# A change to a kernel

A Trainium2 kernel in raw Bass. Each change is traced through the code before it is run; then its result is given, and at the end why.

## The kernel

This version passes the check below. Parts that the changes do not touch are left out, as marked.

~~~python
import math
from contextlib import ExitStack
import numpy as np
import concourse.bass as bass
from concourse import mybir
F32 = mybir.dt.float32
BF16 = mybir.dt.bfloat16
ALU = mybir.AluOpType
ACT = mybir.ActivationFunctionType
AX = mybir.AxisListType
P = 128
D = 128
T = 512
NC = T // P
# ... lines 15 to 19 left out
class Chain:
    def __init__(self, eng, sem):
        self.eng, self.sem, self.n = eng, sem, 0
    def restart(self):
        self.eng.sem_clear(self.sem)
        self.n = 0
    def __call__(self, ins):
        self.n += 1
        ins.then_inc(self.sem, 1)
        self.eng.wait_ge(self.sem, self.n)
class Rows:
    def __init__(self, nc, ctx, tag, x_dram):
        def sb(name, shape, dt=F32):
            return ctx.enter_context(nc.sbuf_tensor(f"{tag}_{name}", shape, dt))
        def sem(name):
            return nc.alloc_semaphore(f"{tag}_{name}")
        self.nc = nc
        self.x_dram = x_dram.rearrange("b (c p) d -> b p c d", p=P)
# ... lines 38 to 44 left out
        self.xT = sb("xT", [D, T])
# ... lines 46 to 51 left out
        self.xn_turned = sem("xn_turned")
        self.xT_ready = sem("xT_ready")
    def load(self, sp, b, at):
        sp.wait_ge(self.x_free, b + 1)
        sp.dma_start(self.x[:], self.x_dram[at]).then_inc(self.x_loaded, 16)
    def before_loop(self, dve):
        dve.memset(self.half[:], -0.5).then_inc(self.half_ready, 1)
        dve.memset(self.stats[:], 0.0).then_inc(self.x_free, 1)
    def root(self, pool, b):
        pool.wait_ge(self.half_ready, 1)
        pool.wait_ge(self.var_ready, b + 1)
        pool.tensor_tensor(self.rstd[:], self.var_eps[:], self.half[:], ALU.pow).then_inc(self.rstd_ready, 1)
    def moments_of(self, dve, chain, b):
        dve.wait_ge(self.x_loaded, b * 16 + 16)
        for c in range(NC):
            last = dve.bn_stats(self.stats[:, c, :], self.x[:, c, :])
        chain(last)
        for c in range(NC):
            last = dve.bn_aggr(self.moments[:, c, :], self.stats[:, c, :])
        chain(last)
        dve.tensor_scalar(self.var_eps[:], self.moments[:, :, 1], EPS, None, ALU.add).then_inc(self.var_ready, 1)
    def normalise(self, dve, b):
        dve.wait_ge(self.rstd_ready, b + 1)
        for c in range(NC):
            last = dve.tensor_scalar(self.xn[:, c, :], self.x[:, c, :], self.moments[:, c, 0:1],
                                     self.rstd[:, c:c + 1], ALU.subtract, ALU.mult)
            last.then_inc(self.xn_ready, 1)
        dve.wait_ge(self.xn_ready, b * NC + NC)
        dve.sem_inc(self.x_free, 1)
    def turn(self, pe, bank, ident, b):
        pe.wait_ge(self.xn_ready, b * NC + NC)
        for c in range(NC):
            last = pe.transpose(bank[:, c * P:(c + 1) * P], self.xn[:, c, :], ident[:])
        last.then_inc(self.xn_turned, 1)
# ... lines 86 to 94 left out
        def sb(name, shape, dt=F32):
            return ctx.enter_context(nc.sbuf_tensor(f"{tag}_{name}", shape, dt))
        def sem(name):
            return nc.alloc_semaphore(f"{tag}_{name}")
        def ps(name):
            return ctx.enter_context(nc.psum_tensor(f"{tag}_{name}_ps", [P, 512], F32))
        rows = Rows(nc, ctx, tag, x_dram)
        ident = sb("ident", [P, P])
# ... lines 103 to 139 left out
        a_ps = ps("a")
        b_ps = a_ps if causal else ps("b")
        q_ps, k_ps = (scores_ps[0], scores_ps[1]) if causal else (b_ps, a_ps)
        weights = sem("weights")
# ... lines 144 to 163 left out
        dve_chain = sem("dve_chain")
        loads = [(ident[:], dram["ident"])]
# ... lines 166 to 183 left out
        block = ctx.enter_context(nc.Block())
        @block.sync
        def _(sp):
            for dst, src in loads:
                sp.dma_start(dst, src).then_inc(weights, 16)
            rows.load(sp, 0, 0)
            with sp.Fori(0, batches) as b:
                rows.load(sp, b + 1, (b + 1) % batches)
                sp.wait_ge(s_ready, b + 1)
                sp.dma_start(s_rows[b], s_out[:]).then_inc(s_stored, 16)
                sp.wait_ge(s_stored, b * 16 + 16)
                sp.sem_inc(s_free, 1)
# ... lines 196 to 495 left out
def mixed_attention_phase(nc, dram, tag, x_dram, s_dram, batches):
# ... lines 497 to 503 left out
    with nc.cleanup_on_exit(), ExitStack() as ctx:
        def sb(name, shape, dt=F32):
            return ctx.enter_context(nc.sbuf_tensor(f"{tag}_{name}", shape, dt))
        def sem(name):
            return nc.alloc_semaphore(f"{tag}_{name}")
        def ps(name):
            return ctx.enter_context(nc.psum_tensor(f"{tag}_{name}_ps", [P, 512], F32))
        rows = Rows(nc, ctx, tag, x_dram)
        ident = sb("ident", [P, P])
# ... lines 513 to 533 left out
        weights = sem("weights")
# ... lines 535 to 544 left out
        dve_chain = sem("dve_chain")
        loads = [(ident[:], dram["ident"]), (w_in[:], dram["L2_w_in"]), (w_out[:], dram["L2_WoutT"]),
# ... lines 547 to 555 left out
        block = ctx.enter_context(nc.Block())
        @block.sync
        def _(sp):
            for dst, src in loads:
                sp.dma_start(dst, src).then_inc(weights, 16)
            rows.load(sp, 0, 0)
            def store(b):
                sp.wait_ge(s_ready, b + 2)
                sp.dma_start(s_rows[b], s_out[:]).then_inc(s_stored, 16)
                sp.wait_ge(s_stored, b * 16 + 16)
                sp.sem_inc(s_free, 1)
            with sp.Fori(0, batches - 1) as b:
                rows.load(sp, b + 1, b + 1)
                store(b)
            store(batches - 1)
        @block.gpsimd
        def _(pool):
# ... lines 573 to 607 left out
            def body(b, last):
                mix_q(b, 2)
                if not last:
                    rows.root(pool, b + 1)
                mix_q(b, 3)
                if not last:
                    mix_q(b + 1, 0)
                    mix_v(b + 1, 0)
                    mix_q(b + 1, 1)
                    for g in range(1, NG):
                        mix_v(b + 1, g)
# ... lines 619 to 622 left out
        def _(act):
# ... lines 624 to 650 left out
            def body(b, last):
                for n in range(PV_LAG, U + 1):
                    step(b, n)
                    if n == TURN + 1 and not last:
                        copies(b + 1)
                if not last:
                    for n in range(PV_LAG):
                        step(b + 1, n)
                keep_oT(b)
# ... lines 660 to 663 left out
        def _(dve):
# ... lines 665 to 729 left out
            def body(b, last):
# ... lines 731 to 754 left out
        def _(pe):
            pe.wait_ge(weights, 16 * len(loads))
            def turn(b):
                pe.wait_ge(rows.xn_ready, b * NC + NC)
                for c in range(NC):
                    last = pe.transpose(p_ps[2][:, c * P:(c + 1) * P], rows.xn[:, c, :], ident[:])
                last.then_inc(rows.xn_turned, 1)
# ... lines 762 to 812 left out
            def body(b, last):
# ... lines 814 to 831 left out
            with pe.Fori(0, batches - 1) as b:
                body(b, False)
            body(batches - 1, True)
class Gate:
    def __init__(self, nc, ctx, tag, x_dram, s_dram, out_dram):
        def sb(name):
            return ctx.enter_context(nc.sbuf_tensor(f"{tag}_{name}", [P, NC, D], F32))
        def sem(name):
            return nc.alloc_semaphore(f"{tag}_{name}")
        self.x_rows, self.s_rows, self.out_rows = (
            a.rearrange("b (c p) d -> b p c d", p=P) for a in (x_dram, s_dram, out_dram))
# ... lines 843 to 850 stand in the diff
    def load(self, sp, b):
# ... lines 852 to 874 stand in the diff
        dve.wait_ge(self.out_full, b + 1)
        dve.sem_inc(self.free, 1)
    def before_loop(self, pool):
        pool.sem_inc(self.free, 1)
        pool.sem_inc(self.out_free, 1)
    def store(self, sp, b):
        sp.wait_ge(self.out_full, b + 1)
        sp.dma_start(self.out_rows[b], self.out[:]).then_inc(self.stored, 16)
        sp.wait_ge(self.stored, b * 16 + 16)
        sp.sem_inc(self.out_free, 1)
def experts_phase(nc, dram, tag, kind, x_dram, s_dram, out_dram, batches):
    E = 8
    capacity, lora, top1 = kind == "capacity", kind == "lora", kind == "top1"
    I = {"capacity": 256, "lora": 64, "top1": 512}[kind]
    PAIR = max(1, P // I)
    K = max(1, I // P)
    G = E // PAIR
    CAPACITY = NB * T // E
    GR = 16
    with nc.cleanup_on_exit(), ExitStack() as ctx:
        def sb(name, shape, dt=F32):
            return ctx.enter_context(nc.sbuf_tensor(f"{tag}_{name}", shape, dt))
        def sem(name):
            return nc.alloc_semaphore(f"{tag}_{name}")
        def ps(name):
            return ctx.enter_context(nc.psum_tensor(f"{tag}_{name}_ps", [P, 512], F32))
        rows = Rows(nc, ctx, tag, x_dram)
        gate = Gate(nc, ctx, tag, x_dram, s_dram, out_dram)
        ident = sb("ident", [P, P])
        rank = sb("rank", [P, NC, E])
        w_gate = sb("w_gate", [D, GR if top1 else E])
        w1 = sb("w1", [D, G * K, P])
        w2 = sb("w2", [P, E * K, D])
        hidden = sb("hidden", [P, 2, K, T])
        logits = sb("logits", [P, NC, E])
        eq = sb("eq", [P, NC, E])
        first = sb("first", [P, NC, E])
        second = sb("second", [P, NC, E])
        top = sb("top", [P, NC])
        top_rank = sb("top_rank", [P, NC])
        top2 = sb("top2", [P, NC])
        diff = sb("diff", [P, NC, E] if top1 else [P, NC])
        weight = sb("weight", [P, NC])
        weight2 = sb("weight2", [P, NC])
        gates = sb("gates", [P, NC, E])
        gates_now = sb("gates_now", [P, NC, E])
        xT_next = sb("xT_next", [D, T])
        gatesT = sb("gatesT", [E, T])
        if capacity:
            picked, zeros, count = sb("picked", [E, T]), sb("zeros", [E, T]), sb("count", [E, T])
            carry = sb("carry", [E, 1])
            capped = sb("capped", [P, NC, E])
        if lora:
            b_gate = sb("b_gate", [P, E])
# ... lines 929 to 936 left out
        hidden_ps = [ps("hidden0"), ps("hidden1")]
        y_ps = [ps("y0"), ps("y1")]
        a_ps, router_ps, gatesT_ps, extra_ps = ps("a"), ps("router"), ps("gatesT"), ps("extra")
        weights = sem("weights")
# ... lines 941 to 943 left out
        logits_done = sem("logits_done")
        diff_ready, weight_ready = sem("diff_ready"), sem("weight_ready")
        gates_ready = sem("gates_ready")
        gates_turned, gatesT_ready = sem("gates_turned"), sem("gatesT_ready")
        back_turned = sem("back_turned")
        bias_done = sem("bias_done")
        hidden_done, hidden_ready = sem("hidden_done"), sem("hidden_ready")
        y_done, y_taken = sem("y_done"), sem("y_taken")
        dve_chain = sem("dve_chain")
        pre = {"capacity": "L0", "lora": "L2f", "top1": "L3f"}[kind]
        loads = [(ident[:], dram["ident"]), (rank[:], dram["rank"]), (w_gate[:], dram[f"{pre}_w_gate"]),
# ... lines 955 to 961 left out
        block = ctx.enter_context(nc.Block())
        @block.sync
        def _(sp):
            for dst, src in loads:
                sp.dma_start(dst, src).then_inc(weights, 16)
            rows.load(sp, 0, 0)
            with sp.Fori(0, batches) as b:
                gate.load(sp, b)
                rows.load(sp, b + 1, (b + 1) % batches)
                gate.store(sp, b)
        @block.gpsimd
        def _(pool):
            gate.before_loop(pool)
            if top1:
                pool.wait_ge(gate_weights, 2)
                pool.tensor_tensor(wg_norm[:], wg_norm[:], wg_half[:], ALU.pow).then_inc(gate_weights, 1)
            rows.root(pool, 0)
            with pool.Fori(0, batches) as b:
                rows.root(pool, b + 1)
        @block.scalar
        def _(act):
            act.wait_ge(weights, 16 * len(loads))
            if top1:
                act.wait_ge(gate_weights, 5)
                act.activation(wg_unitT[:], a_ps[0:GR, 0:E], ACT.Copy).then_inc(gate_weights, 1)
            def keep_next(r):
                act.wait_ge(rows.xn_turned, r + 1)
                act.activation(xT_next[:], a_ps[:], ACT.Copy).then_inc(next_ready, 1)
            def keep_reduced(r):
                act.wait_ge(reduced_done, r + 1)
                act.activation(reducedT[:], gatesT_ps[0:GR, :], ACT.Copy).then_inc(reduced_ready, 1)
            def exp_diff(r):
                act.wait_ge(diff_ready, r + 1)
                act.activation(diff[:], diff[:], ACT.Exp).then_inc(weight_ready, 1)
# ... lines 996 to 1000 left out
            with act.Fori(0, batches) as b:
                for g in range(G):
                    if g >= 2:
                        act.wait_ge(y_done, b * E + (g - 1) * PAIR)
                    for k in range(K):
                        n = g * K + k
                        act.wait_ge(hidden_done, b * G * K + (n + 1))
                        bias = b1[:, n:n + 1] if top1 else 0.0
                        act.activation(hidden[:, g % 2, k, :], hidden_ps[n % 2][:], act_fn,
                                       bias=bias).then_inc(hidden_ready, 1)
                    if g == TURN // PAIR + 1:
                        keep_next(b + 1)
                    if top1 and g == TURN + 2:
# ... lines 1014 to 1020 stand in the diff
            rows.before_loop(dve)
            dve.wait_ge(weights, 16 * len(loads))
            if capacity:
                dve.memset(zeros[:], 0.0)
                chain(dve.memset(carry[:], 0.0))
            if top1:
                chain(dve.tensor_tensor(wg_sq[:], wg[:], wg[:], ALU.mult))
                dve.memset(wg_half[:], 0.5).then_inc(gate_weights, 1)
                dve.tensor_reduce(wg_norm[:], wg_sq[:], AX.X, ALU.add).then_inc(gate_weights, 1)
# ... lines 1030 to 1033 left out
            def wide(a):
                return a[:].unsqueeze(2).to_broadcast([P, NC, E])
            def one_hot(dst, top_value):
                chain(dve.tensor_reduce(top_value[:], logits[:], AX.X, ALU.max))
                chain(dve.tensor_tensor(eq[:], logits[:], wide(top_value), ALU.is_equal))
                chain(dve.tensor_tensor(eq[:], eq[:], rank[:], ALU.mult))
                chain(dve.tensor_reduce(top_rank[:], eq[:], AX.X, ALU.max))
                chain(dve.tensor_tensor(dst[:], eq[:], wide(top_rank), ALU.is_equal))
            def route_first(r):
                dve.wait_ge(logits_done, r + 1)
# ... lines 1044 to 1049 left out
            def route_second(r):
                if top1:
                    dve.tensor_tensor(diff[:], logits[:], wide(top), ALU.subtract).then_inc(diff_ready, 1)
                else:
                    chain(dve.scalar_tensor_tensor(logits[:], first[:], -3.0e38, logits[:], ALU.mult, ALU.add))
                    one_hot(second, top2)
                    dve.tensor_tensor(diff[:], top2[:], top[:], ALU.subtract).then_inc(diff_ready, 1)
            def weigh(r):
                dve.wait_ge(weight_ready, r + 1)
                if top1:
                    chain(dve.tensor_reduce(weight[:], diff[:], AX.X, ALU.add))
                    chain(dve.reciprocal(weight[:], weight[:]))
                    dve.tensor_tensor(gates[:], first[:], wide(weight), ALU.mult).then_inc(gates_ready, 1)
                else:
                    chain(dve.tensor_scalar(weight[:], diff[:], 1.0, None, ALU.add))
                    chain(dve.reciprocal(weight[:], weight[:]))
                    if lora:
                        chain(dve.tensor_scalar(weight[:], weight[:], 2.0, None, ALU.mult))
                    chain(dve.tensor_tensor(weight2[:], diff[:], weight[:], ALU.mult))
                    dve.tensor_tensor(first[:], first[:], wide(weight), ALU.mult)
                    chain(dve.tensor_tensor(second[:], second[:], wide(weight2), ALU.mult))
                    dve.tensor_tensor(gates[:], first[:], second[:], ALU.add).then_inc(gates_ready, 1)
                dve.wait_ge(gates_ready, r + 1)
            def turned_gates(r):
                if not lora:
                    dve.wait_ge(gates_turned, r + 1)
                if capacity:
# ... lines 1077 to 1082 left out
                    dve.sem_inc(gatesT_ready, 1)
                if top1:
                    dve.tensor_copy(gatesT[:], gatesT_ps[0:E, :]).then_inc(gatesT_ready, 1)
            rows.moments_of(dve, chain, 0)
            rows.normalise(dve, 0)
            dve.sem_inc(y_taken, 2)
# ... lines 1089 to 1124 left out
        def _(pe):
            pe.wait_ge(weights, 16 * len(loads))
            if top1:
                pe.wait_ge(gate_weights, 4)
                pe.transpose(a_ps[0:GR, 0:E], wg_unit[:], ident[0:E, 0:E]).then_inc(gate_weights, 1)
                pe.wait_ge(gate_weights, 6)
            def reduce_rows(r):
                pe.wait_ge(next_ready, r + 1)
                pe.matmul(gatesT_ps[0:GR, :], w_gate[:], xT_next[:], start=True, stop=True).then_inc(reduced_done, 1)
            def router(r):
                pe.wait_ge(reduced_ready if top1 else next_ready, r + 1)
                for c in range(NC):
                    lhsT = (reducedT if top1 else xT_next)[:, c * P:(c + 1) * P]
                    last = pe.matmul(router_ps[:, c * E:(c + 1) * E], lhsT, (wg_unitT if top1 else w_gate)[:],
                                     start=True, stop=True)
                last.then_inc(logits_done, 1)
            def turn_gates(r):
                pe.wait_ge(gates_ready, r + 1)
                for c in range(NC):
                    last = pe.transpose(gatesT_ps[0:E, c * P:(c + 1) * P], gates[:, c, :], ident[:])
                last.then_inc(gates_turned, 1)
# ... lines 1146 to 1151 left out
            with pe.Fori(0, batches) as b:
                pe.wait_ge(rows.xT_ready, b + 1)
                def hidden_tiles(g):
                    for k in range(K):
                        n = g * K + k
                        if n >= 2:
                            pe.wait_ge(hidden_ready, b * G * K + (n - 1))
                        pe.matmul(hidden_ps[n % 2][:], w1[:, n, :], rows.xT[:], start=True,
                                  stop=True).then_inc(hidden_done, 1)
                def outputs(g):
                    pe.wait_ge(hidden_ready, b * G * K + (g + 1) * K)
                    for e in range(g * PAIR, (g + 1) * PAIR):
                        pe.wait_ge(y_taken, b * E + (e + 1))
# ... lines 1165 to 1169 left out
                        last.then_inc(y_done, 1)
# ... lines 1171 to 1179 left out
                if not lora:
                    pe.wait_ge(gatesT_ready, b + 1)
                hidden_tiles(2)
                if not lora:
                    for c in range(NC):
                        if capacity:
                            last = pe.transpose(router_ps[:, 64 + c * E:64 + (c + 1) * E],
                                                gatesT[:, c * P:(c + 1) * P], ident[0:E, 0:E])
                        else:
                            last = pe.matmul(extra_ps[:, c * D:(c + 1) * D], gatesT[:, c * P:(c + 1) * P], b2[:],
                                             start=True, stop=True)
                    last.then_inc(back_turned if capacity else bias_done, 1)
                outputs(1)
                for g in range(3, G):
                    hidden_tiles(g)
                    outputs(g - 1)
# ... lines 1196 to 1201 stand in the diff
    U = R2 * G
    DV = D // S
    NP = R2 + S
    with nc.cleanup_on_exit(), ExitStack() as ctx:
        def sb(name, shape, dt=F32):
            return ctx.enter_context(nc.sbuf_tensor(f"{tag}_{name}", shape, dt))
        def sem(name):
            return nc.alloc_semaphore(f"{tag}_{name}")
        def ps(name):
            return ctx.enter_context(nc.psum_tensor(f"{tag}_{name}_ps", [P, 512], F32))
        rows = Rows(nc, ctx, tag, x_dram)
        ident = sb("ident", [P, P])
# ... lines 1214 to 1226 left out
        a_ps = ps("a")
        v_ps = [ps("v0"), ps("v1")]
        weights = sem("weights")
# ... lines 1230 to 1239 left out
        dve_chain = sem("dve_chain")
        loads = [(ident[:], dram["ident"]), (wq[:], dram["L1_Mq"]), (wv[:], dram["L1_Mv"])]
# ... lines 1242 to 1247 left out
        block = ctx.enter_context(nc.Block())
        @block.sync
        def _(sp):
            for dst, src in loads:
                sp.dma_start(dst, src).then_inc(weights, 16)
            rows.load(sp, 0, 0)
            with sp.Fori(0, batches) as b:
                rows.load(sp, b + 1, (b + 1) % batches)
                sp.wait_ge(o_taken, b * 2 + 4)
                sp.dma_start(s_rows[b], s_out[:]).then_inc(s_stored, 16)
                sp.wait_ge(s_stored, b * 16 + 16)
                sp.sem_inc(s_free, 1)
        @block.gpsimd
        def _(pool):
            pool.sem_inc(s_free, 1)
            rows.root(pool, 0)
            with pool.Fori(0, batches) as b:
                rows.root(pool, b + 1)
        @block.scalar
        def _(act):
            def keep_twice(b):
                rows.keep_turned(act, a_ps, b)
                act.activation(xT_twice[:], grouped(a_ps).unsqueeze(2)
                               .to_broadcast([D, G, 2, T // G]), ACT.Copy).then_inc(twice_ready, 1)
# ... lines 1272 to 1429 left out
def local_transformer_phase(nc, dram, tag, x_dram, s_dram, out_dram, batches):
    L, H, W = 2, 8, 64
    HP = H // 2
    HID = 341
# ... lines 1434 to 1436 left out
    KEYS = P + W
    with nc.cleanup_on_exit(), ExitStack() as ctx:
        def sb(name, shape, dt=F32):
            return ctx.enter_context(nc.sbuf_tensor(f"{tag}_{name}", shape, dt))
        def sem(name):
            return nc.alloc_semaphore(f"{tag}_{name}")
        def ps(name):
            return ctx.enter_context(nc.psum_tensor(f"{tag}_{name}_ps", [P, 512], F32))
        rows = Rows(nc, ctx, tag, x_dram)
        gate = Gate(nc, ctx, tag, x_dram, s_dram, out_dram)
        x = gate.y
        ident, ident16 = sb("ident", [P, P]), sb("ident16", [P, P], BF16)
# ... lines 1449 to 1455 left out
        w1, w2 = sb("w1", [D, L, 2 * HID]), sb("w2", [P, L, 3, D])
# ... lines 1457 to 1479 left out
        a_ps, b_ps = ps("a"), ps("b")
# ... lines 1481 to 1484 left out
        weights = sem("weights")
# ... lines 1486 to 1500 left out
        up_done, gelu_ready, mixed_ready = sem("up_done"), sem("gelu_ready"), sem("mixed_ready")
        down_done = sem("down_done")
        pads = sem("pads")
        dve_chain, pool_chain = sem("dve_chain"), sem("pool_chain")
        loads = [(ident[:], dram["ident"]), (band[:], dram["band"]),
# ... lines 1506 to 1519 left out
        block = ctx.enter_context(nc.Block())
        @block.sync
        def _(sp):
            for dst, src in loads:
                sp.dma_start(dst, src).then_inc(weights, 16)
            rows.load(sp, 0, 0)
            with sp.Fori(0, batches) as b:
                gate.load(sp, b)
                rows.load(sp, b + 1, (b + 1) % batches)
                gate.store(sp, b)
# ... lines 1530 to 1572 left out
        def _(act):
# ... lines 1574 to 1578 left out
            def first(b, l, j):
# ... lines 1580 to 1606 left out
            def gelu_tile(b, l, k):
# ... lines 1608 to 1611 left out
                act.activation(gelu[0:m, k % 2, :], up_banks[l][(2 * k + 1) % len(up_banks[l])][0:m, :], ACT.Gelu,
                               bias=b1[0:m, l, 1, k:k + 1]).then_inc(gelu_ready, 1)
# ... lines 1614 to 1617 left out
            with act.Fori(0, batches) as b:
                for l in range(L):
                    if l:
                        act.wait_ge(x_turned, b * 2 * L + (2 * l + 1))
                        shift(a_ps).then_inc(hT_ready, 1)
# ... lines 1623 to 1639 left out
                    def keep_oT(c):
# ... lines 1641 to 1643 left out
                        act.activation(oT[:, c % 2].rearrange("p k t -> p (k t)"), o_ps[c % 2][:],
                                       ACT.Copy).then_inc(oT_ready, 1)
# ... lines 1646 to 1651 left out
                    shift(a_ps).then_inc(hT_ready, 1)
                    if l < L - 1:
                        for k in range(3):
                            gelu_tile(b, l, k)
                act.wait_ge(h_back, b * L + L)
                act.wait_ge(x_turned, b * 2 * L + (2 * L + 1))
                shift(t_ps[0]).then_inc(hT_ready, 1)
                for i in range(3 * NC + 4):
                    project_slot(b + 1, 0, i)
# ... lines 1661 to 1667 stand in the diff
            rows.before_loop(dve)
            dve.memset(neg_half[:], -0.5)
            dve.memset(neg_one[:], -1.0)
            dve.memset(hT[W:D, 0:1], 0.0)
            dve.memset(qT[:], 0.0)
            chain(dve.memset(probs[:], 0.0))
            dve.sem_inc(pads, 1)
            dve.wait_ge(weights, 16 * len(loads))
# ... lines 1676 to 1685 left out
            dve.tensor_copy(ident16[:], ident[:]).then_inc(tables, 1)
            dve.tensor_copy(band16[:], band[:]).then_inc(tables, 1)
            def rotate(b, l, n):
# ... lines 1689 to 1706 left out
                if kind:
                    dve.tensor_tensor(cos_part[:, n % 2, :], cos_part[:, n % 2, :],
                                      sin_part[:, n % 2, :], ALU.add).then_inc(k_rotated, 1)
            def mix(b, l, k):
                m = HK[k]
                dve.wait_ge(gelu_ready, b * L * 3 + (l * 3 + k + 1))
# ... lines 1713 to 1722 left out
            with dve.Fori(0, batches) as b:
                chain.restart()
                for l in range(L):
# ... lines 1726 to 1755 left out
                    dve.sem_inc(x_ready, 1)
# ... lines 1757 to 1763 left out
                    dve.tensor_scalar(var_eps[:], moments[:, :, 1], EPS, None, ALU.add).then_inc(lvar_ready, 1)
# ... lines 1765 to 1772 left out
                    dve.tensor_scalar(hnT[:], a_ps[:], ln_g[:, l:l + 1], ln_b[:, l:l + 1], ALU.mult,
                                      ALU.add).then_inc(hnT_ready, 1)
                    chain(dve.tensor_tensor(x[:], x[:], b2[:, l:l + 1, :].to_broadcast([P, NC, D]), ALU.add))
                    if l < L - 1:
                        for k in range(3):
                            mix(b, l, k)
                        add_down(b, l)
                        dve.sem_inc(x_ready, 1)
                rotate(b + 1, 0, 1)
                for k in range(3):
                    rotate(b + 1, 0, k + 2)
# ... lines 1784 to 1790 stand in the diff
        @block.tensor
        def _(pe):
            pe.wait_ge(weights, 16 * len(loads))
            pe.wait_ge(tables, 2)
            def turn(src):
                for c in range(NC):
                    last = pe.transpose(a_ps[:, c * P:(c + 1) * P], src[:, c, :], ident[:])
                return last
# ... lines 1799 to 1831 left out
            def up(b, l, k):
                m, ring = HK[k], up_banks[l]
                for j in (2 * k, 2 * k + 1):
                    if j >= len(ring):
                        before = j - len(ring)
                        pe.wait_ge(gelu_ready if before % 2 else mixed_ready, b * L * 3 + (l * 3 + before // 2 + 1))
                    first = (j % 2) * HID + k * P
# ... lines 1839 to 1852 left out
            with pe.Fori(0, batches) as b:
                for l in range(L):
                    if l:
                        pe.wait_ge(x_ready, b * (2 * L - 1) + 2 * l)
                        turn(x).then_inc(x_turned, 1)
# ... lines 1858 to 1862 left out
                    def scores(i):
# ... lines 1864 to 1867 left out
                        for hh in range(2):
                            dst = score_banks[i % 3][:, hh * KEYS + lo:(hh + 1) * KEYS]
# ... lines 1870 to 1885 left out
                    def products(i):
# ... lines 1887 to 1891 left out
                        for n, cc in enumerate(parts):
                            for hh in range(2):
                                h, at = 2 * hp + hh, hh * len(parts) + n
# ... lines 1895 to 1914 left out
                    turn(x).then_inc(x_turned, 1)
# ... lines 1916 to 1925 left out
                    turn(hn).then_inc(hn_turned, 1)
# ... lines 1927 to 1942 left out
def constants():
    out = {}
    out["ident"] = np.eye(P, dtype=np.float32)
    i, j = np.arange(P)[:, None], np.arange(P)[None, :]
    out["causal"] = np.where(j > i, NEG_BIG, 0.0).astype(np.float32)
    tok = np.arange(T).reshape(NC, P).T
    out["keep_triu"] = (np.arange(T)[None, None, :] >= tok[:, :, None]).astype(np.float32)
    out["rank"] = np.broadcast_to(8.0 - np.arange(8), (P, NC, 8)).astype(np.float32).copy()
    f = np.arange(D)
    out["L0_head_scale"] = ((f[:, None] // 8 == np.arange(16)[None, :]) / math.sqrt(8)).astype(np.float32)
    inv = 1.0 / 10000.0 ** (np.arange(0, 8, 2) / 8)
    ang = (np.arange(T)[None, :].astype(np.float32) * inv.astype(np.float32)[f % 4][:, None]).astype(np.float64)
# ... lines 1955 to 1960 stand in the diff
    inv = (1.0 / 10000.0 ** (half / 64)).astype(np.float32)
    t = np.arange(T).astype(np.float32)
    fr = np.concatenate([t[:, None] * inv[None, :]] * 2, axis=1).astype(np.float32).astype(np.float64)
    base = ((half + 0.4 * 64) / (1.4 * 64)).astype(np.float64)
    power = (t - T // 2) / 32.0
    sc = np.concatenate([base[None, :] ** power[:, None]] * 2, axis=1)
    sign = np.where(np.arange(64) < 32, -1.0, 1.0)[None, :]
    tabs = [np.cos(fr) * sc * 8.0, np.sin(fr) * sc * sign * 8.0, np.cos(fr) / sc, np.sin(fr) / sc * sign]
    out["L1_rotary"] = np.stack(tabs).reshape(4, NC, P, 64).transpose(2, 0, 1, 3).astype(np.float32).copy()
    return out
def layouts(a):
# ... lines 1972 to 1986 left out
    swap = (np.arange(128) // 8) * 8 + (np.arange(128) + 4) % 8
    w, bias = a["L2_attn_Wqkv"], a["L2_attn_bqkv"]
    out["L2_w_in"] = np.stack([w[0:128].T, w[128:256].T, w[256:384].T, w[0:128][swap].T, w[128:256][swap].T], axis=1)
    out["L2_b_in"] = np.stack([bias[0:128], bias[0:128][swap], bias[128:256], bias[128:256][swap]], axis=1)
    out["L2_b_v"] = bias[256:384]
    out["L2_pre"] = np.repeat(a["L2_attn_Wpre"].T, 8, axis=0)
    out["L2_post"] = np.repeat(a["L2_attn_Wpost"].T, 8, axis=1)
    out["L2_WoutT"] = a["L2_attn_Wout"].T
    out["L2_attn_bout"] = a["L2_attn_bout"]
# ... lines 1996 to 2005 stand in the diff
    out["L3f_w1"] = a["L3_ffn_w1"].transpose(1, 0, 2).reshape(128, 32, 128)
    out["L3f_w2"] = a["L3_ffn_w2"].reshape(32, 128, 128).transpose(1, 0, 2)
    out["L3f_b1"] = a["L3_ffn_b1"].reshape(32, 128).T
    out["L3_ffn_b2"] = a["L3_ffn_b2"]
    return out
def program(nc, dram, x_in, x_out, layers, batches):
    scratch = [nc.dram_tensor(f"x_after_{n}", (batches, T, D), F32, kind="Internal").ap() for n in layers[:-1]]
    xs = [x_in] + scratch + [x_out]
    s = nc.dram_tensor("attention_out", (batches, T, D), F32, kind="Internal").ap()
    for n, layer in enumerate(layers):
        src, dst = xs[n], xs[n + 1]
        if layer == 0:
            attention_phase(nc, dram, "a0", "causal", src, s, batches)
            experts_phase(nc, dram, "f0", "capacity", src, s, dst, batches)
        elif layer == 1:
            grouped_attention_phase(nc, dram, "a1", src, s, batches)
# ... lines 2022 to 2028 stand in the diff
def build(nc, inputs, layers, batches):
    arrays, dram = {}, {}
    host = {**constants(), **layouts(inputs), "x": inputs["L0_attn_x"]}
    for name, a in host.items():
        arrays[f"in_{name}"] = np.ascontiguousarray(a)
        dram[name] = nc.dram_tensor(f"in_{name}", a.shape, mybir.dt.from_np(a.dtype), kind="ExternalInput").ap()
    out = nc.dram_tensor("out", (batches, T, D), F32, kind="ExternalOutput").ap()
    program(nc, dram, dram["x"], out, layers, batches)
# ... lines 2037 to 2045 left out
~~~

## The check

Each version is built for the chip and then run in the instruction-level simulator with its race detector on. The run must end, and the outputs must be finite and agree with the reference within bounds. A version can fail by a data race, a semaphore race, a deadlock, NaN or inf, wrong values, a read of memory that it has not written, or a refusal by the build. The simulator fills memory that was never written with NaN and refuses most reads of bytes that still belong to an earlier tile.

## Change 1, to the kernel above

~~~diff
--- before.py
+++ after.py
@@ -843,8 +843,8 @@
         self.x, self.s, self.y, self.e, self.out = sb("gx"), sb("gs"), sb("y"), sb("ge"), sb("gout")
         self.loaded = sem("gate_loaded")
         self.free = sem("gate_free")
-        self.neg_abs_ready = sem("neg_abs_ready")
-        self.exp_ready = sem("exp_ready")
+        self.y_full = sem("y_full")
+        self.sigmoid_ready = sem("sigmoid_ready")
         self.out_full = sem("out_full")
         self.stored = sem("stored")
         self.out_free = sem("out_free")
@@ -852,23 +852,18 @@
         sp.wait_ge(self.free, b + 1)
         sp.dma_start(self.x[:], self.x_rows[b]).then_inc(self.loaded, 16)
         sp.dma_start(self.s[:], self.s_rows[b]).then_inc(self.loaded, 16)
-    def exp(self, act, b):
-        act.wait_ge(self.neg_abs_ready, b + 1)
-        act.activation(self.e[:], self.e[:], ACT.Exp).then_inc(self.exp_ready, 1)
+    def sigmoid(self, act, b):
+        act.wait_ge(self.y_full, b + 1)
+        act.activation(self.e[:], self.y[:], ACT.Sigmoid).then_inc(self.sigmoid_ready, 1)
     def finish(self, dve, chain, b):
-        self.finish_first(dve, b)
+        self.finish_first(dve)
         self.finish_rest(dve, chain, b)
-    def finish_first(self, dve, b):
-        dve.scalar_tensor_tensor(self.e[:], self.y[:], -1.0, self.y[:], ALU.mult,
-                                 ALU.min).then_inc(self.neg_abs_ready, 1)
+    def finish_first(self, dve):
+        dve.sem_inc(self.y_full, 1)
     def finish_rest(self, dve, chain, b):
         dve.wait_ge(self.loaded, b * 32 + 32)
         chain(dve.tensor_tensor(self.s[:], self.s[:], self.y[:], ALU.mult))
-        dve.wait_ge(self.exp_ready, b + 1)
-        chain(dve.scalar_tensor_tensor(self.y[:], self.y[:], 0.0, self.e[:], ALU.is_ge, ALU.max))
-        dve.tensor_scalar(self.e[:], self.e[:], 1.0, None, ALU.add)
-        chain(dve.tensor_tensor(self.s[:], self.s[:], self.y[:], ALU.mult))
-        chain(dve.reciprocal(self.e[:], self.e[:]))
+        dve.wait_ge(self.sigmoid_ready, b + 1)
         chain(dve.tensor_tensor(self.s[:], self.s[:], self.e[:], ALU.mult))
         dve.wait_ge(self.out_free, b + 1)
         dve.tensor_tensor(self.out[:], self.s[:], self.x[:], ALU.add).then_inc(self.out_full, 1)
@@ -1014,7 +1009,7 @@
                         keep_reduced(b + 1)
                 rows.keep_turned(act, a_ps, b + 1)
                 exp_diff(b + 1)
-                gate.exp(act, b)
+                gate.sigmoid(act, b)
         @block.vector
         def _(dve):
             chain = Chain(dve, dve_chain)
@@ -1196,6 +1191,226 @@
                 outputs(G - 1)
                 if not lora:
                     turn_gates(b + 1)
+class Count:
+    def __init__(self, loop, at):
+        self.loop, self.at = loop, at
+    def plus(self, n):
+        return Count(self.loop, self.at + n)
+    def of(self, per, n):
+        fixed = self.at * per + n
+        return fixed if self.loop is None else self.loop * (2 * per) + fixed
+    def number(self):
+        return self.of(1, 0)
+def lora_phase(nc, dram, tag, x_dram, s_dram, out_dram, batches):
+    E, G = 8, 4
+    with nc.cleanup_on_exit(), ExitStack() as ctx:
+        def sb(name, shape, dt=F32):
+            return ctx.enter_context(nc.sbuf_tensor(f"{tag}_{name}", shape, dt))
+        def sem(name):
+            return nc.alloc_semaphore(f"{tag}_{name}")
+        def ps(name):
+            return ctx.enter_context(nc.psum_tensor(f"{tag}_{name}_ps", [P, 512], F32))
+        rows = Rows(nc, ctx, tag, x_dram)
+        gate = Gate(nc, ctx, tag, x_dram, s_dram, out_dram)
+        ident = sb("ident", [P, P])
+        rank = sb("rank", [P, NC, E])
+        w_gate = sb("w_gate", [D, E])
+        b_gate = sb("b_gate", [P, E])
+        w1, w2 = sb("w1", [D, G, P]), sb("w2", [P, G, D])
+        pick = sb("pick", [E, G, P])
+        xT = sb("xT2", [D, 2, T])
+        logits, eq = sb("logits", [P, NC, E]), sb("eq", [P, NC, E])
+        first, second = sb("first", [P, NC, E]), sb("second", [P, NC, E])
+        top, top_rank, top2 = sb("top", [P, NC]), sb("top_rank", [P, NC]), sb("top2", [P, NC])
+        diff, weight = sb("diff", [P, 2, NC]), sb("weight", [P, 2, NC])
+        gates = sb("gates", [P, NC, E])
+        gatesT = sb("gatesT", [E, T])
+        raw = sb("raw", [P, 2, T])
+        hidden = sb("hidden", [P, G, T])
+        hidden_ps = [ps("hidden0"), ps("hidden1")]
+        gates_ps = [ps("gates0"), ps("gates1")]
+        y_ps = [ps("y0"), ps("y1")]
+        a_ps, gatesT_ps = ps("a"), ps("gatesT")
+        weights = sem("weights")
+        logits_done, diff_ready, weight_ready = sem("logits_done"), sem("diff_ready"), sem("weight_ready")
+        gates_ready, gates_turned, gatesT_ready = sem("gates_ready"), sem("gates_turned"), sem("gatesT_ready")
+        hidden_done, gelu_ready, spread_done = sem("hidden_done"), sem("gelu_ready"), sem("spread_done")
+        hidden_ready, y_done, y_taken = sem("hidden_ready"), sem("y_done"), sem("y_taken")
+        dve_chain = sem("dve_chain")
+        loads = [(ident[:], dram["ident"]), (rank[:], dram["rank"]), (w_gate[:], dram["L2f_w_gate"]),
+                 (b_gate[:], dram["L2_ffn_bg"].partition_broadcast(P)), (w1[:], dram["L2f_w1"]),
+                 (w2[:], dram["L2f_w2"]), (pick[:], dram["L2f_pick"])]
+        LAST = batches - 1
+        def bodies(eng, body):
+            with eng.Fori(0, (batches - 2) // 2) as i:
+                body(Count(i, 0), 0, 2)
+                body(Count(i, 1), 1, 2)
+            body(Count(None, LAST - 1), 0, 1)
+            body(Count(None, LAST), 1, 0)
+        block = ctx.enter_context(nc.Block())
+        @block.sync
+        def _(sp):
+            for dst, src in loads:
+                sp.dma_start(dst, src).then_inc(weights, 16)
+            rows.load(sp, 0, 0)
+            rows.load(sp, 1, 1)
+            def body(j, n, left):
+                b = j.number()
+                gate.load(sp, b)
+                if left >= 2:
+                    rows.load(sp, j.plus(2).number(), j.plus(2).number())
+                gate.store(sp, b)
+            bodies(sp, body)
+        @block.gpsimd
+        def _(pool):
+            gate.before_loop(pool)
+            rows.root(pool, 0)
+            rows.root(pool, 1)
+            def body(j, n, left):
+                if left >= 2:
+                    rows.root(pool, j.plus(2).number())
+            bodies(pool, body)
+        @block.scalar
+        def _(act):
+            act.sem_inc(gelu_ready, 2)
+            act.wait_ge(weights, 16 * len(loads))
+            def keep_xT(b, buf):
+                act.wait_ge(rows.xn_turned, b.of(1, 1))
+                act.activation(xT[:, buf, :], a_ps[:], ACT.Copy).then_inc(rows.xT_ready, 1)
+            def weigh(b):
+                act.wait_ge(diff_ready, b.of(1, 1))
+                act.activation(weight[:], diff[:], ACT.Sigmoid).then_inc(weight_ready, 1)
+            def keep_gatesT(b):
+                act.wait_ge(gates_turned, b.of(1, 1))
+                act.activation(gatesT[:], gatesT_ps[0:E, :], ACT.Copy).then_inc(gatesT_ready, 1)
+            def body(j, n, left):
+                for g in range(G):
+                    act.wait_ge(hidden_done, j.of(G, g + 1))
+                    act.wait_ge(hidden_ready, j.of(G, g + 1))
+                    act.activation(raw[:, g % 2, :], hidden_ps[g % 2][:], ACT.Gelu).then_inc(gelu_ready, 1)
+                    if g == 1 and left:
+                        keep_xT(j.plus(1), 1 - n)
+                act.wait_ge(y_done, j.of(1, 1))
+                act.activation(gate.e[:].rearrange("p c d -> p (c d)"), y_ps[n][:],
+                               ACT.Sigmoid).then_inc(gate.sigmoid_ready, 1)
+                if left:
+                    weigh(j.plus(1))
+                    keep_gatesT(j.plus(1))
+            first_batch = Count(None, 0)
+            keep_xT(first_batch, 0)
+            weigh(first_batch)
+            keep_gatesT(first_batch)
+            bodies(act, body)
+        @block.vector
+        def _(dve):
+            chain = Chain(dve, dve_chain)
+            rows.before_loop(dve)
+            dve.sem_inc(hidden_ready, 2)
+            dve.wait_ge(weights, 16 * len(loads))
+            def wide(a):
+                return a.unsqueeze(2).to_broadcast([P, NC, E])
+            def one_hot(dst, top_value):
+                chain(dve.tensor_reduce(top_value[:], logits[:], AX.X, ALU.max))
+                chain(dve.tensor_tensor(eq[:], logits[:], wide(top_value[:]), ALU.is_equal))
+                chain(dve.tensor_tensor(eq[:], eq[:], rank[:], ALU.mult))
+                chain(dve.tensor_reduce(top_rank[:], eq[:], AX.X, ALU.max))
+                chain(dve.tensor_tensor(dst[:], eq[:], wide(top_rank[:]), ALU.is_equal))
+            def route(b):
+                dve.wait_ge(logits_done, b.of(1, 1))
+                src = a_ps[:, 0:NC * E].rearrange("p (c e) -> p c e", c=NC)
+                chain(dve.tensor_tensor(logits[:], src, b_gate[:].unsqueeze(1).to_broadcast([P, NC, E]), ALU.add))
+                one_hot(first, top)
+                chain(dve.scalar_tensor_tensor(logits[:], first[:], -3.0e38, logits[:], ALU.mult, ALU.add))
+                one_hot(second, top2)
+                dve.tensor_tensor(diff[:, 0], top[:], top2[:], ALU.subtract)
+                dve.tensor_tensor(diff[:, 1], top2[:], top[:], ALU.subtract).then_inc(diff_ready, 1)
+            def weigh(b):
+                dve.wait_ge(weight_ready, b.of(1, 1))
+                dve.scalar_tensor_tensor(first[:], first[:], 2.0, wide(weight[:, 0]), ALU.mult, ALU.mult)
+                chain(dve.scalar_tensor_tensor(second[:], second[:], 2.0, wide(weight[:, 1]), ALU.mult, ALU.mult))
+                dve.tensor_tensor(gates[:], first[:], second[:], ALU.add).then_inc(gates_ready, 1)
+            def body(j, n, left):
+                chain.restart()
+                if left:
+                    rows.normalise(dve, j.plus(1).number())
+                for g in range(G):
+                    dve.wait_ge(gelu_ready, j.of(G, g + 3))
+                    dve.wait_ge(spread_done, j.of(G, g + 1))
+                    dve.tensor_tensor(hidden[:, g, :], raw[:, g % 2, :], gates_ps[g % 2][:],
+                                      ALU.mult).then_inc(hidden_ready, 1)
+                if left:
+                    route(j.plus(1))
+                dve.wait_ge(y_done, j.of(1, 1))
+                dve.wait_ge(gate.loaded, j.of(32, 32))
+                y = y_ps[n][:].rearrange("p (c d) -> p c d", c=NC)
+                chain(dve.tensor_tensor(gate.s[:], gate.s[:], y, ALU.mult))
+                if left:
+                    weigh(j.plus(1))
+                dve.wait_ge(gate.sigmoid_ready, j.of(1, 1))
+                chain(dve.tensor_tensor(gate.s[:], gate.s[:], gate.e[:], ALU.mult))
+                dve.sem_inc(y_taken, 1)
+                dve.wait_ge(gate.out_free, j.of(1, 1))
+                dve.tensor_tensor(gate.out[:], gate.s[:], gate.x[:], ALU.add).then_inc(gate.out_full, 1)
+                if left >= 2:
+                    rows.moments_of(dve, chain, j.plus(2).number())
+                dve.wait_ge(gate.out_full, j.of(1, 1))
+                dve.sem_inc(gate.free, 1)
+            rows.moments_of(dve, chain, 0)
+            rows.normalise(dve, 0)
+            route(Count(None, 0))
+            weigh(Count(None, 0))
+            rows.moments_of(dve, chain, 1)
+            bodies(dve, body)
+        @block.tensor
+        def _(pe):
+            pe.wait_ge(weights, 16 * len(loads))
+            def router(b, buf):
+                pe.wait_ge(rows.xT_ready, b.of(1, 1))
+                for c in range(NC):
+                    last = pe.matmul(a_ps[:, c * E:(c + 1) * E], xT[:, buf, c * P:(c + 1) * P], w_gate[:],
+                                     start=True, stop=True)
+                last.then_inc(logits_done, 1)
+            def turn_gates(b):
+                pe.wait_ge(gates_ready, b.of(1, 1))
+                for c in range(NC):
+                    last = pe.transpose(gatesT_ps[0:E, c * P:(c + 1) * P], gates[:, c, :], ident[:])
+                last.then_inc(gates_turned, 1)
+            def hidden_tile(j, n, g):
+                pe.wait_ge(gelu_ready, j.of(G, g + 1))
+                pe.matmul(hidden_ps[g % 2][:], w1[:, g, :], xT[:, n, :], start=True, stop=True).then_inc(hidden_done, 1)
+            def spread(j, n, g):
+                pe.wait_ge(hidden_ready, j.of(G, g + 1))
+                pe.matmul(gates_ps[g % 2][:], pick[:, g, :], gatesT[:], start=True, stop=True).then_inc(spread_done, 1)
+            def outputs(j, n):
+                pe.wait_ge(y_taken, j.of(1, 1))
+                pe.wait_ge(hidden_ready, j.of(G, G + 2))
+                for c in range(NC):
+                    for g in range(G):
+                        last = pe.matmul(y_ps[n][:, c * D:(c + 1) * D], hidden[:, g, c * P:(c + 1) * P], w2[:, g, :],
+                                         start=(g == 0), stop=(g == G - 1))
+                last.then_inc(y_done, 1)
+            def body(j, n, left):
+                hidden_tile(j, n, 0)
+                hidden_tile(j, n, 1)
+                pe.wait_ge(gatesT_ready, j.of(1, 1))
+                spread(j, n, 0)
+                spread(j, n, 1)
+                if left:
+                    rows.turn(pe, a_ps, ident, j.plus(1).number())
+                hidden_tile(j, n, 2)
+                spread(j, n, 2)
+                hidden_tile(j, n, 3)
+                spread(j, n, 3)
+                if left:
+                    router(j.plus(1), 1 - n)
+                outputs(j, n)
+                if left:
+                    turn_gates(j.plus(1))
+            pe.sem_inc(y_taken, 2)
+            rows.turn(pe, a_ps, ident, 0)
+            router(Count(None, 0), 0)
+            turn_gates(Count(None, 0))
+            bodies(pe, body)
 def grouped_attention_phase(nc, dram, tag, x_dram, s_dram, batches):
     G, S, W = 8, 8, 64
     R2 = S // 2
@@ -1661,7 +1876,7 @@
                     if i in (3, 5, 7):
                         gelu_tile(b, L - 1, (i - 3) // 2)
                     if i == 9:
-                        gate.exp(act, b)
+                        gate.sigmoid(act, b)
         @block.vector
         def _(dve):
             chain = Chain(dve, dve_chain)
@@ -1784,7 +1999,7 @@
                     mix(b, L - 1, k)
                 rotate(b + 1, 0, 5)
                 add_down(b, L - 1)
-                gate.finish_first(dve, b)
+                gate.finish_first(dve)
                 for n in range(6, N_ROT):
                     rotate(b + 1, 0, n)
                 gate.finish_rest(dve, chain, b)
@@ -1955,6 +2170,8 @@
     root = 8.0 ** -0.25
     out["L2_cos"] = (np.cos(ang) * root).astype(np.float32)
     out["L2_sin"] = (np.sin(ang) * np.where(f % 8 < 4, -1.0, 1.0)[:, None] * root).astype(np.float32)
+    e, g = np.arange(8)[:, None, None], np.arange(4)[None, :, None]
+    out["L2f_pick"] = (e == 2 * g + f[None, None, :] // 64).astype(np.float32)
     k = np.arange(192)[None, :] - 64
     out["band"] = np.where((k > i) | (k < i - 64), NEG_BAND, 0.0).astype(np.float32)
     half = np.arange(0, 64, 2).astype(np.float32)
@@ -1996,10 +2213,7 @@
     out["L2f_w_gate"] = a["L2_ffn_Wg"].T
     out["L2_ffn_bg"] = a["L2_ffn_bg"]
     out["L2f_w1"] = a["L2_ffn_W1"].reshape(4, 128, 128).transpose(2, 0, 1)
-    w2 = np.zeros((128, 8, 128), a["L2_ffn_W2"].dtype)
-    w2[0:64, 0::2] = a["L2_ffn_W2"][0::2].transpose(2, 0, 1)
-    w2[64:128, 1::2] = a["L2_ffn_W2"][1::2].transpose(2, 0, 1)
-    out["L2f_w2"] = w2
+    out["L2f_w2"] = a["L2_ffn_W2"].transpose(0, 2, 1).reshape(4, 128, 128).transpose(1, 0, 2)
     out["L3_w_in"] = a["L3_attn_W"].reshape(128, 3, 128)
     out["L3f_w_gate"] = a["L3_ffn_wg_red"].T
     out["L3_ffn_wg"] = a["L3_ffn_wg"]
@@ -2022,7 +2236,7 @@
             local_transformer_phase(nc, dram, "f1", src, s, dst, batches)
         elif layer == 2:
             mixed_attention_phase(nc, dram, "a2", src, s, batches)
-            experts_phase(nc, dram, "f2", "lora", src, s, dst, batches)
+            lora_phase(nc, dram, "f2", src, s, dst, batches)
         else:
             attention_phase(nc, dram, "a3", "triu", src, s, batches)
             experts_phase(nc, dram, "f3", "top1", src, s, dst, batches)
~~~

### Trace

1. The hunks in diff order:
   - Gate: semaphores become `y_full` and `sigmoid_ready`. `finish_first` becomes a bare `sem_inc`, and `finish_rest` loses the max/reciprocal steps.
   - experts ACT: `gate.exp` becomes `gate.sigmoid`.
   - New `Count` and `lora_phase`: eight PSUM tensors, two-way `xT`, `raw`, `hidden_ps`, `gates_ps`, `y_ps`.
   - Local transformer: the two Gate calls are renamed.
   - Constants: `L2f_pick` is added.
   - Layouts: `L2f_w2` is repacked.
   - Program: layer 2 calls `lora_phase`.

2. Gate. Can `dve.sem_inc(self.y_full, 1)` fire before y has landed? It is a sequencer operation, so it needs an earlier wait on the writer. The old `finish_first` read y on DVE at this same point. In the local phase, `add_down(b, l)` is followed by a bare `dve.sem_inc(x_ready, 1)`. The lines writing y are left out, so no fault is shown. ACT writes e and reads y; DVE waits on `sigmoid_ready` b+1 before reading e or leaving. The result s·y·sigmoid(y)+x equals the removed stable formula.

3. Layouts. The old code shows W2 as [e, out 128, in 64]. `transpose(0, 2, 1).reshape(4, 128, 128)` gives row (e%2)·64+in of group e//2, and `transpose(1, 0, 2)` gives [p, g, d]. `pick[e,g,p]` is 1 where e = 2g + p//64, so the spread yields the gate of each hidden row's expert. Scaling hidden by the gate before a linear W2 equals scaling afterwards. The softmax over two logits becomes sigmoid(top−top2) and sigmoid(top2−top), each times 2.0, matching the old `weight` times 2.0.

4. Loop cover, with batches = 8: i = 0..2 runs batches 0 to 5, then 6 (left 1) and 7 (left 0). The deepest load is i = 2, at 1, plus 2 = batch 7. Parity n equals j mod 2. The value of batches is not printed; an even count fits.

5. Rows. x_free is 1 after the memset and 2 after normalise(0), when load(1) goes; normalise(1) in body 0 makes it 3, so load(2) goes. moments_of(1) waits for 32. var_eps for j+2 is written after normalise(j+1) waited on `rstd_ready`, so root(j+1) has read it. xn for j+1 is overwritten after route(j), whose `logits_done` follows xT_ready(j) and xn_turned(j).

6. The tile ring, with t = 4j+g. `gelu_ready` starts at 2: hidden_tile t waits t+1, which means gelu t−2 has finished reading the bank; DVE waits t+3, which means gelu t itself. `hidden_ready` starts at 2: ACT waits t+1 and spread waits t+1, both meaning product t−2. For t = 0 and 1 the seeds suffice; t = 2 needs product 0; the last, t = 31, waits 32, product 29. `outputs` waits 4j+6, all four products of j.

7. Other buffers. keep_xT(j+1) writes the half used by j−1; ACT has already seen `hidden_done` of j, and the Trainium skill (TensorE) says matmuls complete in program order. hidden is rewritten after DVE waited `y_done` j+1. gatesT is rewritten after `gates_turned`, which follows the spreads. gates is rewritten after DVE saw `spread_done`. a_ps: turn(j+2) follows turn_gates(j+1), hence gates_ready(j+1), hence route's read. These hold.

8. Deadlock, body j. ACT's keep_xT(j+1) after g = 1 needs the turn, which PE issues after spread 1, with gatesT from the previous body. PE tile 2 needs gelu 0; the router needs xT; DVE's four products precede route; outputs need only those products; ACT's sigmoid needs y_done; weigh(j+1) follows it, and DVE's weigh precedes its `sigmoid_ready` wait. SP issues the x load before the store that needs `out_full`. There is no cycle.

9. Semaphores. `y_taken` is seeded with 2 by PE itself; waits for 1 and 2 are met by that seed, and 3 needs DVE's increment for j = 0. chain.restart clears after each increment was waited on. No ambiguous wait appears.

10. Operands and space. Eight PSUM tensors of [P, 512] F32 fill eight banks exactly. Each DVE instruction has at most one PSUM tensor input: gates_ps with raw, y with gate.s, a_ps with b_gate. The chains cover reads of first, second and top2. The matmul groups in `y_ps[n]` are closed column by column.

11. y_ps is shared by two readers. ACT: `act.wait_ge(y_done, j.of(1, 1))`, then a Sigmoid reading all of `y_ps[n][:]`. DVE: the same `y_done` wait, a `gate.loaded` wait, then `chain(dve.tensor_tensor(gate.s[:], gate.s[:], y, ALU.mult))` reading the same bank. Does anything order these? ACT's read increments `sigmoid_ready`, but DVE waits on it only after its own y read and weigh. DVE's chain semaphore is never waited on by ACT. DVE's next signal, `gates_ready`, reaches ACT only through keep_gatesT, after the Sigmoid.

12. For j = 0 both are released at y_done = 1 on y0; for j = 1, at 2 on y1; for j = 7, at 8. All 128 partitions and all 512 columns coincide. The PSUM page of the Trainium skill says two engines touching one bank and quadrant at once raise `PSUM_COLLISION`, with ScalarE and VectorE reads against each other included and mostly wrong data returned. route(j+1) may delay DVE, but it is no ordering, and the final batch has no route at all.

13. Does the old path do this? There, y for the gate sat in SBUF (`self.y`), where two readers do not meet in a PSUM bank. The direct double read of y_ps is new. Both are reads, so ordinary data-hazard checking would find no changed byte; only a bank-conflict check catches it.

14. Forecast: the rings, loop counts, layouts and waits close. The one open place is the unordered ACT and DVE reading of `y_ps[n]` in every batch, which is a bank conflict on the skill's terms. If the checker ignores read against read, the version passes with correct values. The weight lies slightly with the conflict.

Verdict before the run: it fails with a data race (chance of passing: 47 in 100).

### Result

The version failed with a data race.

~~~text
PsumBankConflict: PSUM bank conflict (core 0): DVE READ(f2_y0_ps) and the earlier Activation READ(f2_y0_ps) both use PSUM bank 4, partitions 0-31, and nothing orders them: the earlier instruction is Activation instruction #6436 and engine DVE is only synchronized with Activation instructions through #6435.
Prior Instruction I-9739 : ACT Activation wait:S[f2_y_done]>=R[Activation_tmp_9736] out=[dt.float32@f2_ge_set:[[512, 128], [1, 512]]] in=[dt.float32@f2_y0_ps_set:[[512, 128], [1, 512]], 0, 1, 0] func=ActivationFunctionType.Sigmoid  update:S[f2_sigmoid_ready]++1
Current Instruction I-9961 : DVE TensorTensor wait:S[f2_gate_loaded]>=R[DVE_tmp_9958] out=[dt.float32@f2_gs_set:[[512, 128], [1, 512]]] in=[dt.float32@f2_gs_set:[[512, 128], [1, 512]], dt.float32@f2_y0_ps_set:[[512, 128], [1, 512]]] op=AluOpType.mult  update:S[f2_dve_chain]++1
~~~

## Trying a fix

Steps 11 and 12 found this: I-9739 is ACT's Sigmoid over `y_ps[n]`, I-9961 DVE's product with `gate.s`, both on bank 4, and DVE is synchronized only through #6435, one short of #6436. Waiting for `sigmoid_ready` before that product orders every batch and both banks.

~~~diff
--- before.py
+++ after.py
@@ -1343,9 +1343,9 @@
                 dve.wait_ge(y_done, j.of(1, 1))
                 dve.wait_ge(gate.loaded, j.of(32, 32))
+                dve.wait_ge(gate.sigmoid_ready, j.of(1, 1))
                 y = y_ps[n][:].rearrange("p (c d) -> p c d", c=NC)
                 chain(dve.tensor_tensor(gate.s[:], gate.s[:], y, ALU.mult))
                 if left:
                     weigh(j.plus(1))
-                dve.wait_ge(gate.sigmoid_ready, j.of(1, 1))
                 chain(dve.tensor_tensor(gate.s[:], gate.s[:], gate.e[:], ALU.mult))
                 dve.sem_inc(y_taken, 1)
~~~

The wait for j+1 counts the Sigmoid of batch j itself, so DVE reads the bank only after ACT has finished. The Sigmoid needs `y_done` and earlier ACT work, none of which waits for this DVE product or for `weigh(j+1)`, so no cycle appears. No count or buffer changes. The remaining risk is a fault that the stop hid, in later batches or in layer 3, where the new bare `y_full` increment rests on left-out lines. Chance of passing: 86 in 100.

The patched version passed the check.

The run confirms that the patch cures the fault: the Sigmoid now comes before DVE's product in every batch. It shows no second fault; the patched version was not run on a chip. Given up is the overlap of that product with the Sigmoid. The try said that the bare `y_full` increment in layer 3 rests on left-out lines.

## Why change 1 failed

The deciding rule is the checker's and the Trainium skill's (PSUM): ScalarE and VectorE may not touch one bank and quadrant at once, read against read included. A shared wait for the matmul orders each reader after TensorE, but not the readers with each other.

Before the change the gate read `self.y` from SBUF. The kernel was not run on a chip, but by the skill's trn2 measurements overlapping reads raise a hardware error and mostly return wrong data, so overlap would do harm.

The trace in hindsight. The forecast was right, and steps 11 and 12 decided it. Step 13 correctly contrasts the old gate.

Step 1 is false in "the two Gate calls are renamed": only `gate.exp` becomes `gate.sigmoid`, while `gate.finish_first` keeps its name and loses the argument `b`. Step 8 overstates in "outputs need only those products": `outputs` also has `pe.wait_ge(y_taken, j.of(1, 1))`, which step 9 then treats, and no deadlock follows.

Step 2's view of y rested on left-out lines, in `add_down` and in the DVE code of `experts_phase`, and step 4's "batches = 8" was an assumption it admitted. Step 14's doubt, "If the checker ignores read against read", is settled: the checker reports two READs. The patched version, which only moves the `sigmoid_ready` wait, also supports the layouts of step 3 and the rings of step 6 under the simulator.

To carry over. When a change lets two of TensorE, ScalarE and VectorE access the same quadrant of one PSUM bank, check that something orders the two accesses, even if both are reads. A shared wait on the matmul leaves two readers of its result unordered.
